# A change to a kernel

A Trainium2 kernel in Tile for eight cores. Each change is traced through the code before it is run; then its result is given, and at the end why.

## The inputs

From the reference program:

~~~python
kernel_name = 'mk_conv_seq_d1_conv_nchw256_3f3193'
~~~

The reference program's inputs, by name, type and shape, before any split over the cores:

~~~text
x: bfloat16 [32, 256, 28, 28]
L0_conv_w_conv1: bfloat16 [256, 256, 4, 3]
L0_conv_w_center: bfloat16 [256, 256, 1, 1]
L0_conv_b_center: bfloat16 [256]
L0_conv_gamma: bfloat16 [256]
L0_conv_beta: bfloat16 [256]
~~~

## The kernel

This version passes the check below. Lines that stand in the diff are not repeated here, as marked.

~~~python
import ml_dtypes
import numpy as np
from concourse import mybir, bass
from concourse.libnrt import PhysicalAddress
from concourse.replica_groups import get_dma_mask_from_physical, logical_to_physical_core_id
BF = mybir.dt.bfloat16
F32 = mybir.dt.float32
ALU = mybir.AluOpType
ACTF = mybir.ActivationFunctionType
ENG = mybir.EngineType
AXX = mybir.AxisListType.X
EPS = 1e-5
NI = 4
HW = 784
def input_shard_spec():
    return {"x": (("core_a", "core_b", "hbm"), None, None, None)}
TAPS = [(-1, 1.0), (1, 1.0), (2, 1.0), (4, 1.0), (5, 1.0), (0, 1 / 2), (3, 1 / 2),
        (7, 1 / 11), (10, 1 / 11), (8, 1 / 11), (11, 1 / 11), (6, 1 / 14), (9, 1 / 14)]
VALID = [(0, 28, 0, 28), (0, 27, 0, 28), (0, 27, 1, 28), (1, 28, 0, 28), (1, 28, 0, 27),
         (0, 28, 0, 27), (0, 28, 1, 28),
# ... lines 21 to 144 stand in the diff
                    return wt[o][bi][:, 2 * (t - a) + ct, c0:c0 + n]
        def add(o_, a_, b_):
            nc.vector.tensor_tensor(o_, a_, b_, ALU.add)
        def rows(t):
# ... lines 149 to 161 stand in the diff
        def pool_image(i):
            X = rows(xc[i][:])
# ... lines 164 to 181 stand in the diff
                dy, dx = SHIFT[t]
                return xc[i][:, ct].rearrange("p (r c) -> p r c", c=28)[:, r0 + dy:r1 + dy, c0 + dx:c1 + dx]
            if t == 5:
                return v2[i][:, ct, r0 + 1:r1 + 1, c0 + 1:c1 + 1]
            if t == 6:
                return v2[i][:, ct, r0:r1, c0 - 1:c1 - 1]
            if t == 8:
                return b32[i][:, ct, r0 - a + 2:r1 - a + 2, 1:29]
            if t == 10:
# ... lines 191 to 242 stand in the diff
                m, e2, var, a, nm, sh = (tot[:, q:q + 1] for q in range(6))
                gamma, beta, bias = (par[:, g, q:q + 1] for q in range(3))
                nc.vector.scalar_tensor_tensor(var, m, m, e2, ALU.mult, ALU.subtract, reverse1=True)
                nc.vector.scalar_tensor_tensor(nm, m, bias, bias, ALU.add, ALU.subtract, reverse1=True)
                nc.vector.tensor_scalar(var, var, 0.0, EPS, ALU.max, ALU.add)
                nc.scalar.activation(var, var, ACTF.Sqrt)
                nc.vector.reciprocal(var, var)
# ... lines 250 to 286 stand in the diff
                for arm in tc.SwitchCoreId([ENG.Pool, ENG.SP], n=128):
# ... lines 288 to 430 stand in the diff
~~~

## The check

Each version is built for the chip and then run in the instruction-level simulator with its race detector on. The run must end, and the outputs must be finite and agree with the reference within bounds. A version can fail by a data race, a semaphore race, a deadlock, NaN or inf, wrong values, a read of memory that it has not written, or a refusal by the build. The simulator fills memory that was never written with NaN and refuses most reads of bytes that still belong to an earlier tile. Tile gives a tile its slot at its first write; tiles of one tag take their slots in the order in which the code first writes them, while other ready work may be reordered; a deadlock over slots is found when the kernel is built.

## Change 1, to the kernel above

~~~diff
--- before.py
+++ after.py
@@ -21,124 +21,125 @@
          (0, 26, 0, 28), (2, 28, 0, 28), (0, 27, 2, 28), (1, 28, 0, 26), (0, 28, 0, 26), (0, 28, 2, 28)]
 SHIFT = [(0, 0), (1, 0), (1, -1), (-1, 0), (-1, 1)]
 WBATCH = [(0, 1), (1, 5), (5, 7), (7, 11), (11, 13)]
-ORDER = [0, 1, 2, 3, 4, 5, 6, 7, 8, 9, 10, 11, 12]
-GROUPS = [(0, 128, 1), (128, 64, 2), (192, 32, 4), (224, 32, 4)]
+L0A, L0B, L1A, L1B = [0, 1, 2, 3, 4], [5, 6], [7, 9, 11], [8, 10, 12]
+ORDER = L0A + L0B + L1A + L1B
+GROUPS = [(0, 64, 2), (64, 64, 2), (128, 64, 2), (192, 32, 4), (224, 32, 4)]
+NEAR, FAR = ((1, 1), (4, 2)), ((2, 2), (6, 2))
 def kernel(tc, ins, outs):
     nc = tc.nc
     x = ins["x"].rearrange("i c h w -> c i (h w)")
-    w1 = ins["L0_conv_w_conv1"]
+    xi = ins["x"].rearrange("i c h w -> i c (h w)")
+    w1 = ins["L0_conv_w_conv1"].rearrange("o c h w -> o c (h w)")
     wc = ins["L0_conv_w_center"]
     out = outs[0].rearrange("i c h w -> i c (h w)")
-    ident_np = np.eye(128, dtype=np.float32)
-    sel_np = np.zeros((128, 3, 128), np.float32)
+    sel_np = np.zeros((128, 2, 128), np.float32)
     p = np.arange(128)
-    for k, (m, wgt) in enumerate([(128, 1 / 8), (64, 1 / 16), (32, 1 / 32)]):
+    for k, (m, wgt) in enumerate([(64, 1 / 16), (32, 1 / 32)]):
         sel_np[:, k, :] = ((p[:, None] % m) == (p[None, :] % m)) * wgt
-    ident_d = nc.inline_tensor(ident_np.astype(ml_dtypes.bfloat16))
-    sel_d = nc.inline_tensor(sel_np.reshape(128, 384))
+    ident_d = nc.inline_tensor(np.eye(128, dtype=np.float32).astype(ml_dtypes.bfloat16))
+    sel_d = nc.inline_tensor(sel_np.reshape(128, 256))
     with (
         tc.sbuf_pool(name="sb", bufs=1) as pool,
-        tc.sbuf_pool(name="rot", bufs=2) as rot,
         tc.psum_pool(name="ps", bufs=1) as pp,
         tc.tile_pool(name="dr", bufs=1, space=bass.MemoryType.DRAM) as dpool,
     ):
         xc = [pool.tile([128, 2, HW], BF, name=f"xc{i}") for i in range(NI)]
         v2 = [pool.tile([128, 2, 29, 28], BF, name=f"v2_{i}") for i in range(NI)]
         S = [[pool.tile([128, 2, VALID[t][1] - VALID[t][0], VALID[t][3] - VALID[t][2]], BF, name=f"s{t}_{i}")
-              for i in range(NI)] for t in (7, 9, 11)]
-        b32 = [pool.tile([128, 2, 33, 32], BF, name=f"b32_{i}") for i in range(NI)]
-        b33 = [pool.tile([128, 2, 30, 32], BF, name=f"b33_{i}") for i in range(NI)]
-        b34 = [pool.tile([128, 2, 31, 32], BF, name=f"b34_{i}") for i in range(NI)]
-        arena = pool.tile([128, 18944], BF, name="arena")
+              for i in range(NI)] for t in L1A]
+        b32 = [pool.tile([128, 2, 33, 30], BF, name=f"b32_{i}") for i in range(NI)]
+        b33 = [pool.tile([128, 2, 30, 30], BF, name=f"b33_{i}") for i in range(NI)]
+        b34 = [pool.tile([128, 2, 31, 30], BF, name=f"b34_{i}") for i in range(NI)]
+        RX, RXD = 7 * 2 * HW, 8 * HW
+        arena = pool.tile([128, RX + RXD + 2], BF, name="arena")
         used = [0]
         def carve(*shape):
             n = int(np.prod(shape))
             v = arena[:, used[0]:used[0] + n]
             used[0] += n
+            assert used[0] <= RX + RXD
             if len(shape) == 3:
                 v = v.rearrange("p (a b c) -> p a b c", a=shape[0], b=shape[1])
             elif len(shape) == 2:
                 v = v.rearrange("p (a b) -> p a b", a=shape[0])
             return v
-        h2s = [carve(2, 36, 32) for k in range(2)]
-        h5s = [carve(2, 36, 32) for k in range(2)]
-        h3 = carve(2, 36, 32)
-        wr = [carve(128, 12) for ct in range(2)]
-        wraw = [wr, wr]
+        h2s = [carve(2, 37, 30) for k in range(2)]
+        h5s = [carve(2, 32, 30) for k in range(2)]
+        h3 = carve(2, 32, 30)
+        wraw = carve(256, 12)
         wcr = carve(2, 256)
-        wt = [[carve(2 * (b - a), 128) for (a, b) in WBATCH],
-              [pool.tile([128, 2 * (b - a), 128], BF, name=f"wt1_{a}")[:] for (a, b) in WBATCH]]
         warm = carve(512)
-        rxA = arena[:, 0:7 * 2 * HW].rearrange("p (s i f) -> p s i f", s=7, i=2)
-        rxD = arena[:, 7 * 2 * HW:7 * 2 * HW + 8 * HW].rearrange("p (s f) -> p s f", s=8)
+        rx = arena[:, 0:RX].rearrange("p (s q f) -> p s q f", s=7, q=2)
+        rxD = arena[:, RX:RX + RXD].rearrange("p (s f) -> p s f", s=8)
+        wt = [[pool.tile([128, 2 * (b - a), 128], BF, name=f"wt{o}_{a}") for (a, b) in WBATCH] for o in range(2)]
+        ident = pool.tile([128, 128], BF, name="ident")
+        sel = pool.tile([128, 2, 128], F32, name="sel")
+        ones8 = pool.tile([8, 1], F32, name="ones8")
+        zero_t = pool.tile([1, 1], F32, name="zero_t")
+        prm = pool.tile([3, 256], BF, name="prm")
+        prmx = pool.tile([3, 5, 128], BF, name="prmx")
+        par = pool.tile([128, 5, 3], F32, name="par")
+        held = [pool.tile([128, 392], F32, name=f"held{k}") for k in range(2)]
+        res = [pool.tile([128, 2, HW], BF, name=f"res{g}") for g in range(3)] + [pool.tile([128, 1, HW], BF, name="res3")]
         resD = pool.tile([128, 8, HW], BF, name="resD")
         mvD = pool.tile([128, 8, 2], F32, name="mvD")
-        ident = pool.tile([128, 128], BF, name="ident")
-        sel = pool.tile([128, 3, 128], F32, name="sel")
-        ones8 = pool.tile([8, 1], F32, name="ones8")
-        zero_t = pool.tile([128, 1], F32, name="zero_t")
-        convA = pool.tile([128, NI, HW], BF, name="convA")
-        prm = pool.tile([3, 256], BF, name="prm")
-        prmx = pool.tile([3, 4, 128], BF, name="prmx")
-        par = pool.tile([128, 4, 3], F32, name="par")
-        ys = [convA, pool.tile([128, 2, HW], BF, name="y1"), pool.tile([128, 1, HW], BF, name="y2")]
-        res = [None, pool.tile([128, 2, HW], BF, name="res1"), pool.tile([128, 1, HW], BF, name="res2"), resD]
-        rs = [pool.tile([8, 256], F32, name=f"rs{g}") for g in range(3)]
-        recvA = dpool.tile([8, 128, 2, HW], BF, name="recvA")
-        recv = [None] + [dpool.tile([8, 128, 4 // GROUPS[g][2], HW], BF, name=f"recv{g}") for g in (1, 2)]
-        fence = dpool.tile([1, 2], F32, name="fence")
-        def load_x(eng, i):
-            eng.dma_start(out=xc[i][:], in_=x[:, i, :].rearrange("(k p) f -> p k f", p=128))
-        nc.sync.dma_start(out=ident[:], in_=nc_const(nc, ident_d))
-        load_x(nc.sync, 0)
-        nc.scalar.dma_start(out=wcr[:], in_=wc.rearrange("(o p) c h w -> p o (c h w)", p=128))
-        w1r = w1.rearrange("o c h w -> o c (h w)")
-        for ct in range(2):
-            nc.sync.dma_start(out=wraw[0][ct], in_=w1r[0:128, ct * 128:ct * 128 + 128, :])
-        for i in range(1, NI):
-            load_x(nc.sync, i)
+        ys = [pool.tile([128, 2, HW], BF, name=f"y{g}") for g in range(2)]
+        ys += [ys[0], pool.tile([128, 1, HW], BF, name="y3")]
+        rs = [pool.tile([8, 256], F32, name=f"rs{g}") for g in range(4)]
+        recv1 = dpool.tile([8, 2, 128, HW], BF, name="recv1")
+        recv3 = dpool.tile([8, 128, HW], BF, name="recv3")
+        def load_x(i):
+            nc.sync.dma_start(out=xc[i][:], in_=x[:, i, :].rearrange("(k p) f -> p k f", p=128))
+        def load_w(a, n):
+            nc.sync.dma_start(out=wraw[a % 128:a % 128 + n], in_=w1[a:a + n])
+        nc.sync.dma_start(out=ident[:], in_=ident_d[:, :])
+        nc.scalar.dma_start(out=wcr, in_=wc.rearrange("(o p) c h w -> p o (c h w)", p=128))
+        load_x(0)
+        load_w(0, 64)
+        load_x(1)
+        load_w(64, 64)
+        load_x(2)
+        load_x(3)
         for i in (2, 3):
             nc.sync.dma_start(out=v2[i][:, :, 0:28, :].rearrange("p k r c -> p k (r c)"),
                               in_=x[:, i, :].rearrange("(k p) f -> p k f", p=128))
         def late_loads():
-            for ct in range(2):
-                nc.sync.dma_start(out=wraw[1][ct], in_=w1r[128:256, ct * 128:ct * 128 + 128, :])
+            load_w(128, 128)
             for k, nm in enumerate(("gamma", "beta", "b_center")):
                 nc.sync.dma_start(out=prm[k:k + 1, :], in_=ins["L0_conv_" + nm].rearrange("(a c) -> a c", a=1))
-            nc.sync.dma_start(out=sel[:].rearrange("p a b -> p (a b)"), in_=nc_const(nc, sel_d))
-            for pr in range(2):
-                nc.sync.dma_start(out=res[1][:, pr, :], in_=ins["x"][2 * pr:2 * pr + 2, 128:192].rearrange("i c h w -> i c (h w)"))
-            for g in (2, 3):
-                c0 = GROUPS[g][0]
-                nc.sync.dma_start(out=res[g][:, 0, :], in_=ins["x"][:, c0:c0 + 32].rearrange("i c h w -> i c (h w)"))
+            nc.sync.dma_start(out=sel[:].rearrange("p a b -> p (a b)"), in_=sel_d[:, :])
+            for g, (c0, n, par_imgs) in enumerate(GROUPS):
+                for q in range(4 // par_imgs):
+                    dst = resD[:, 0, :] if g == 4 else res[g][:, q, :]
+                    nc.sync.dma_start(out=dst, in_=xi[par_imgs * q:par_imgs * (q + 1), c0:c0 + n])
         nc.vector.memset(warm, 0.0)
         nc.vector.memset(ones8[:], 1.0)
         nc.vector.memset(zero_t[:], 0.0)
         for k in range(2):
-            nc.vector.memset(h2s[k], 0.0)
-        nc.vector.memset(h3[:, :, 3:4, 0:30], 0.0)
-        nc.vector.memset(h3[:, :, 32:34, 0:30], 0.0)
-        def borders(i):
-            if i < 2:
-                nc.gpsimd.memset(h5s[i][:, :, 2:4, :], 0.0)
-                nc.gpsimd.memset(h5s[i][:, :, 32:34, :], 0.0)
-                nc.gpsimd.memset(h5s[i][:, :, 4:32, 28:32], 0.0)
-            nc.gpsimd.memset(b32[i][:, :, 0:2, :], 0.0)
-            nc.gpsimd.memset(b32[i][:, :, 31:33, :], 0.0)
-            nc.gpsimd.memset(b32[i][:, :, 2:31, 30:32], 0.0)
-            nc.gpsimd.memset(b33[i][:, :, :, 30:32], 0.0)
-            nc.gpsimd.memset(b34[i][:, :, :, 30:32], 0.0)
-        def prep_weights(o):
-            for bi, (a, b) in enumerate(WBATCH):
-                pt = pp.tile([128, 1024], BF, name="wps", tag="conv", bufs=7)
-                n = 0
+            nc.vector.memset(h2s[k][:, :, 0:4, :], 0.0)
+            nc.vector.memset(h2s[k][:, :, 32:37, :], 0.0)
+            nc.vector.memset(h2s[k][:, :, 4:32, 0:1], 0.0)
+            nc.vector.memset(h5s[k][:, :, 0:2, :], 0.0)
+            nc.vector.memset(h5s[k][:, :, 30:32, :], 0.0)
+            nc.vector.memset(h5s[k][:, :, 2:30, 28:30], 0.0)
+        nc.vector.memset(h3[:, :, 1:2, :], 0.0)
+        nc.vector.memset(h3[:, :, 30:32, :], 0.0)
+        for i in range(NI):
+            nc.vector.memset(b32[i][:, :, 0:2, :], 0.0)
+            nc.vector.memset(b32[i][:, :, 31:33, :], 0.0)
+        def prep_weights(o, p0, n, batches, tag):
+            for bi in batches:
+                a, b = WBATCH[bi]
+                pt = pp.tile([128, 1024], BF, name="wps", tag=tag, bufs=7 if tag == "conv" else 1)
+                k = 0
                 for t in range(a, b):
                     for ct in range(2):
                         bn = TAPS[t][0]
-                        src = wcr[:, o, ct * 128:ct * 128 + 128] if bn < 0 else wraw[o][ct][:, :, bn]
-                        nc.tensor.transpose(pt[:, n * 128:n * 128 + 128], src, ident[:])
-                        n += 1
-                nc.scalar.activation(wt[o][bi].rearrange("p a b -> p (a b)"), pt[:, 0:n * 128], ACTF.Copy, scale=TAPS[a][1])
+                        src = wcr[p0:p0 + n, o, ct * 128:ct * 128 + 128] if bn < 0 else wraw[p0:p0 + n, ct * 128:ct * 128 + 128, bn]
+                        nc.tensor.transpose(pt[:, k * n:k * n + n], src, ident[p0:p0 + n, p0:p0 + n])
+                        k += 1
+                nc.scalar.activation(wt[o][bi][:, :, p0:p0 + n], pt[:, 0:k * n].rearrange("p (a b) -> p a b", b=n),
+                                     ACTF.Copy, scale=TAPS[a][1])
         def wblk(o, t, ct, c0, n):
             for bi, (a, b) in enumerate(WBATCH):
                 if a <= t < b:
@@ -149,13 +150,15 @@
             return t.rearrange("p k (r c) -> p k r c", c=28)
         def flat(t, a, n):
             return t.rearrange("p k r c -> p k (r c)")[:, :, a:a + n]
+        def accumulate(dst, src):
+            nc.gpsimd.dma_start(out=dst, in_=src, accum_op=ALU.add)
         def pair_rows(i):
             src = rows(xc[i][:])
             if i < 2:
                 nc.gpsimd.tensor_tensor(v2[i][:, :, 1:28, :], src[:, :, 0:27, :], src[:, :, 1:28, :], ALU.add)
                 nc.gpsimd.tensor_copy(v2[i][:, :, 0:29:28, :], src[:, :, 0:28:27, :])
             else:
-                nc.gpsimd.dma_start(out=flat(v2[i][:], 28, 756), in_=xc[i][:, :, 0:756], accum_op=ALU.add)
+                accumulate(flat(v2[i][:], 28, 756), xc[i][:, :, 0:756])
                 nc.gpsimd.tensor_copy(v2[i][:, :, 28, :], src[:, :, 27, :])
         def edges(i):
             nc.scalar.activation(h2s[i % 2][:, :, 4:32, 1:30:28], rows(xc[i][:])[:, :, :, 0:28:27], ACTF.Copy)
@@ -164,18 +167,19 @@
             h2, h5 = h2s[i % 2], h5s[i % 2]
             B2, B3, B4 = b32[i], b33[i], b34[i]
             add(h2[:, :, 4:32, 2:29], X[:, :, :, 0:27], X[:, :, :, 1:28])
-            add(h3[:, :, 4:32, 0:28], h2[:, :, 4:32, 0:28], X)
-            nc.vector.tensor_copy(h3[:, :, 4:32, 28:30], h2[:, :, 4:32, 28:30])
-            add(h5[:, :, 4:32, 0:28], h2[:, :, 4:32, 0:28], h3[:, :, 4:32, 2:30])
-            add(B2[:, :, 2:31, 0:30], h3[:, :, 3:32, 0:30], h3[:, :, 4:33, 0:30])
-            nc.gpsimd.tensor_tensor(S[0][i][:], B2[:, :, 5:31, 1:29], h5[:, :, 8:34, 0:28], ALU.add)
-            add(B3[:, :, :, 0:30], B2[:, :, 1:31, 0:30], h3[:, :, 4:34, 0:30])
-            add(B4[:, :, :, 0:30], B2[:, :, 0:31, 0:30], B2[:, :, 2:33, 0:30])
+            add(h3[:, :, 2:30, 0:28], h2[:, :, 4:32, 0:28], X)
+            nc.vector.tensor_copy(h3[:, :, 2:30, 28:30], h2[:, :, 4:32, 28:30])
+            add(h5[:, :, 2:30, 0:28], h2[:, :, 4:32, 0:28], h3[:, :, 2:30, 2:30])
+            add(B2[:, :, 2:31, :], h3[:, :, 1:30, :], h3[:, :, 2:31, :])
+            nc.gpsimd.tensor_tensor(S[0][i][:], B2[:, :, 5:31, 1:29], h5[:, :, 6:32, 0:28], ALU.add)
+            add(B3[:], B2[:, :, 1:31, :], h3[:, :, 2:32, :])
+            add(B4[:], B2[:, :, 0:31, :], B2[:, :, 2:33, :])
             add(S[1][i][:], B3[:, :, 3:30, 0:26], h2[:, :, 8:35, 0:26])
-            add(S[2][i][:], B4[:, :, 3:31, 4:30], h2[:, :, 8:36, 5:31])
-            nc.gpsimd.dma_start(out=flat(B2[:], 2 * 32 + 1, 25 * 32 + 28), in_=flat(h5, 2 * 32, 25 * 32 + 28), accum_op=ALU.add)
-            nc.gpsimd.dma_start(out=flat(B3[:], 4, 26 * 32 + 26), in_=flat(h2, 32 + 5, 26 * 32 + 26), accum_op=ALU.add)
-            nc.gpsimd.dma_start(out=flat(B4[:], 0, 27 * 32 + 26), in_=flat(h2, 0, 27 * 32 + 26), accum_op=ALU.add)
+            late = flat(h2, 8 * 30 + 5, 28 * 30).rearrange("p k (r c) -> p k r c", c=30)[:, :, :, 0:26]
+            add(S[2][i][:], B4[:, :, 3:31, 4:30], late)
+            accumulate(flat(B2[:], 2 * 30 + 1, 25 * 30 + 28), flat(h5, 0, 25 * 30 + 28))
+            accumulate(flat(B3[:], 4, 26 * 30 + 26), flat(h2, 30 + 5, 26 * 30 + 26))
+            accumulate(flat(B4[:], 0, 27 * 30 + 26), flat(h2, 0, 27 * 30 + 26))
         def moving(t, ct, i, r0, r1):
             a, b, c0, c1 = VALID[t]
             if t < 5:
@@ -191,52 +195,58 @@
                 return b33[i][:, ct, r0 - a:r1 - a, 4:30]
             if t == 12:
                 return b34[i][:, ct, r0 - a:r1 - a, 0:26]
-            return S[(t - 7) // 2][i][:, ct, r0 - a:r1 - a, :]
-        def new_tile():
+            return S[L1A.index(t)][i][:, ct, r0 - a:r1 - a, :]
+        def conv_tile():
             return pp.tile([128, 512], F32, name="cps", tag="conv", bufs=7)
-        def conv_taps(ps, g, imgs, h, taps):
+        def stat_tile():
+            return pp.tile([128, 512], F32, name="sps", tag="stat", bufs=1)
+        def conv_taps(ps, g, q, h, taps, js=None):
             c0, n, par_imgs = GROUPS[g]
             for t in taps:
                 a, b, x0, x1 = VALID[t]
                 r0, r1 = max(a, 14 * h), min(b, 14 * h + 14)
                 for ct in range(2):
-                    for j, i in enumerate(imgs):
+                    for j in js or range(par_imgs):
                         o_ = ps[j * n:(j + 1) * n, 0:392].rearrange("p (r c) -> p r c", c=28)[:, r0 - 14 * h:r1 - 14 * h, x0:x1]
-                        kw = {} if n == 128 else dict(tile_position=(0, j * n))
-                        nc.tensor.matmul(o_, lhsT=wblk(c0 // 128, t, ct, c0 % 128, n), rhs=moving(t, ct, i, r0, r1),
-                                         start=(t == 0 and ct == 0), stop=(t == ORDER[-1] and ct == 1), **kw)
-        groups = [list(range(8))]
+                        nc.tensor.matmul(o_, lhsT=wblk(c0 // 128, t, ct, c0 % 128, n), rhs=moving(t, ct, q * par_imgs + j, r0, r1),
+                                         start=(t == ORDER[0] and ct == 0), stop=(t == ORDER[-1] and ct == 1),
+                                         tile_position=(0, j * n))
         with tc.manual_schedule(engines={ENG.PE, ENG.DVE, ENG.Activation, ENG.Pool, ENG.SP}), tc.collective(
-                replica_groups=groups, sems=10,
-                shared_outs=[r[:] for r in rs] + [rxA, rxD, resD[:], mvD[:], recvA[:], recv[1][:], recv[2][:]]) as cc:
-            sem_stats, sem_A, sem_data = cc.sems[0:3], cc.sems[3:5], {1: cc.sems[5], 2: cc.sems[6]}
-            sem_res, sem_mvD, sem_rawD = cc.sems[7:10]
+                replica_groups=[list(range(8))], sems=15,
+                shared_outs=[r[:] for r in rs] + [arena[:, RX + RXD:], resD[:], mvD[:], recv1[:], recv3[:]]) as cc:
+            sem_stats = cc.sems[0:4]
+            sem_data = [cc.sems[4:6], cc.sems[6:8], cc.sems[8:10], cc.sems[10:12]]
+            sem_res, sem_mvD, sem_rawD = cc.sems[12:15]
             def to_rank0(arm, dst, src, sem):
                 r = arm.logical % 8
                 home = PhysicalAddress.from_phys(logical_to_physical_core_id(arm.logical - r))
                 m = get_dma_mask_from_physical(arm.pa.phys, home.phys)
                 cc.remote_dma(dst, src, remote_sem=sem, pid=home.pnc, routing_id=home.rid, dma_engine_mask=m)
-            def arrivals(arm, sem, times, acquire):
+            def arrivals(arm, sem, runs, times, acquire):
                 tot = 0
-                for r in range(1, 8):
-                    m = get_dma_mask_from_physical(logical_to_physical_core_id(arm.logical + r), arm.pa.phys)
-                    tot += bin(m).count("1")
+                for r, n in runs:
+                    for k in range(r, r + n):
+                        m = get_dma_mask_from_physical(logical_to_physical_core_id(arm.logical + k), arm.pa.phys)
+                        tot += bin(m).count("1")
                 cc.wait_inc(sem, times * tot, acquire=acquire)
             def moments(mv, st):
                 nc.vector.bn_aggr(mv, st[:].rearrange("p a b -> p (a b)"))
                 nc.vector.scalar_tensor_tensor(mv[:, 1:2], mv[:, 0:1], mv[:, 0:1], mv[:, 1:2], ALU.mult, ALU.add)
-            def send_stats(g, st):
+            def send_stats(g):
                 mv = pool.tile([128, 2], F32, name=f"mv{g}")
-                moments(mv[:], st)
-                pr = pp.tile([128, 512], F32, name="sps", tag="stat", bufs=1)
-                k = min(g, 2)
+                moments(mv[:], stats[g])
+                pr = stat_tile()
                 for q in range(2):
-                    nc.tensor.matmul(pr[0:1, q * 128:q * 128 + 128], lhsT=mv[:, q:q + 1], rhs=sel[:, k, :], start=True, stop=True)
+                    nc.tensor.matmul(pr[0:1, q * 128:q * 128 + 128], lhsT=mv[:, q:q + 1], rhs=sel[:, g // 3, :], start=True, stop=True)
                 row = pool.tile([1, 256], F32, name=f"row{g}")
                 nc.scalar.activation(row[:], pr[0:1, 0:256], ACTF.Copy)
                 inc = cc.remote_dma_broadcast_einops(rs[g][:], row[:], remote_sem=sem_stats[g], repeat="R p f -> S (R p) f")
                 cc.wait_inc(sem_stats[g], inc, acquire=[rs[g][:]])
-                return row
+            def totals(g):
+                pt = stat_tile()
+                for q in range(2):
+                    nc.tensor.matmul(pt[:, q:q + 1], lhsT=rs[g][:, q * 128:q * 128 + 128], rhs=ones8[:], start=True, stop=True)
+                return pt
             def coefficients(g, pt):
                 tot = pool.tile([128, 8], F32, name=f"tot{g}")
                 nc.vector.tensor_copy(tot[:, 0:2], pt[:, 0:2])
@@ -250,37 +260,6 @@
                 nc.vector.tensor_tensor(a, var, gamma, ALU.mult)
                 nc.vector.scalar_tensor_tensor(sh, nm, a, beta, ALU.mult, ALU.add)
                 return a, sh
-            def totals(g):
-                pt = pp.tile([128, 512], F32, name="sps2", tag="stat", bufs=1)
-                for q in range(2):
-                    nc.tensor.matmul(pt[:, q:q + 1], lhsT=rs[g][:, q * 128:q * 128 + 128], rhs=ones8[:], start=True, stop=True)
-                return pt
-            def epilogue(g, a, sh, k, src, resid):
-                z = rot.tile([128, 392], F32, name="z", bufs=3)
-                nc.vector.scalar_tensor_tensor(z[:], src, a, resid, ALU.mult, ALU.add)
-                dst = ys[g][:].rearrange("p i f -> p (i f)")[:, k * 392:(k + 1) * 392]
-                nc.scalar.activation(dst, z[:], ACTF.Relu, bias=sh)
-            def deliver_A(h):
-                for arm in tc.SwitchCoreId([ENG.Pool, ENG.SP], n=128):
-                    r = arm.logical % 8
-                    if r == 0:
-                        cc.wait_entry_barrier(synchronizes=[])
-                        nc.sync.dma_start(out=out[2 * h:2 * h + 2, 0:128, :].rearrange("i c f -> c i f"),
-                                          in_=convA[:, 2 * h:2 * h + 2, :])
-                        arrivals(arm, sem_A[h], 1, [recvA[:]] if h else [rxA])
-                        if h == 0:
-                            out_A(0)
-                    else:
-                        to_rank0(arm, recvA[r] if h else rxA[:, r - 1], convA[:, 2 * h:2 * h + 2, :], sem_A[h])
-            def out_A(h):
-                for s in range(1, 8):
-                    nc.sync.dma_start(out=out[4 * s + 2 * h:4 * s + 2 * h + 2, 0:128, :].rearrange("i c f -> c i f"),
-                                      in_=recvA[s] if h else rxA[:, s - 1])
-            def out_A_rest(row):
-                for arm in tc.SwitchCoreId([ENG.SP], n=128):
-                    if arm.logical % 8 == 0:
-                        nc.sync.dma_start(out=fence[:], in_=row[:, 0:2])
-                        out_A(1)
             def deliver(g):
                 c0, n, par_imgs = GROUPS[g]
                 nj = 4 // par_imgs
@@ -288,143 +267,165 @@
                     r = arm.logical % 8
                     if r == 0:
                         cc.wait_entry_barrier(synchronizes=[])
-                        for q in range(nj):
-                            nc.sync.dma_start(out=out[par_imgs * q:par_imgs * (q + 1), c0:c0 + n, :], in_=ys[g][:, q, :])
-                        arrivals(arm, sem_data[g], 1, [recv[g][:]])
-                        for q in range(nj):
-                            for i in range(par_imgs):
-                                k = q * par_imgs + i
-                                nc.sync.dma_start(
-                                    out=out[4 + k:32:4, c0:c0 + n, :].rearrange("s c f -> c s f"),
-                                    in_=recv[g][1:8, i * n:(i + 1) * n, q, :].rearrange("s c f -> c s f"))
+                        for i in range(par_imgs):
+                            nc.sync.dma_start(out=out[i:4:par_imgs, c0:c0 + n, :].rearrange("q c f -> c q f"),
+                                              in_=ys[g][i * n:(i + 1) * n, :, :])
+                        for k, runs in enumerate((NEAR, FAR)):
+                            if g == 1:
+                                acq = [recv1[s:s + m] for s, m in runs]
+                            elif g == 3:
+                                acq = [recv3[s:s + m] for s, m in runs]
+                            else:
+                                acq = [rx[:, s - 1:s + m - 1] for s, m in runs]
+                            arrivals(arm, sem_data[g][k], runs, 1, acq)
+                            for s, m in runs:
+                                if g in (1, 3):
+                                    src = recv1[s:s + m].rearrange("s q (i c) f -> c (s q i) f", c=n) if g == 1 else \
+                                        recv3[s:s + m].rearrange("s (i c) f -> c (s i) f", c=n)
+                                    nc.sync.dma_start(out=out[4 * s:4 * (s + m), c0:c0 + n, :].rearrange("m c f -> c m f"), in_=src)
+                                else:
+                                    for i in range(par_imgs):
+                                        nc.sync.dma_start(
+                                            out=out[4 * s + i:4 * (s + m):par_imgs, c0:c0 + n, :].rearrange("m c f -> c m f"),
+                                            in_=rx[i * n:(i + 1) * n, s - 1:s + m - 1].rearrange("c s q f -> c (s q) f"))
                     else:
-                        to_rank0(arm, recv[g][r], ys[g][:], sem_data[g])
+                        dst = recv1[r].rearrange("q p f -> p q f") if g == 1 else recv3[r] if g == 3 else rx[:, r - 1]
+                        far = any(s <= r < s + m for s, m in FAR)
+                        to_rank0(arm, dst, ys[g][:] if nj > 1 else ys[g][:, 0, :], sem_data[g][int(far)])
             def send_to_rank0(*sends):
                 for arm in tc.SwitchCoreId([ENG.Pool], n=128):
                     r = arm.logical % 8
                     if r:
                         for dst, src, sem in sends:
                             to_rank0(arm, dst(r), src, sem)
-            def finish_D(srcs):
-                c0, n, par_imgs = GROUPS[3]
+            def close(g):
+                a, sh = coefficients(g, totals(g))
+                dst = ys[g][:].rearrange("p i f -> p (i f)")
+                resid = res[g][:].rearrange("p i f -> p (i f)")
+                for k, src in enumerate(srcs[g]):
+                    s_ = slice(k * 392, (k + 1) * 392)
+                    nc.vector.scalar_tensor_tensor(src, src, a, resid[:, s_], ALU.mult, ALU.add)
+                    nc.scalar.activation(dst[:, s_], src, ACTF.Relu, bias=sh)
+                deliver(g)
+            def finish_last():
+                c0, n, par_imgs = GROUPS[4]
                 tot = pool.tile([128, 2], F32, name="totD")
-                pt = pp.tile([128, 512], F32, name="sps3", tag="stat", bufs=1)
+                pt = stat_tile()
                 z = [xc[k][:].rearrange("p k f -> p (k f)").bitcast(F32) for k in range(4)]
+                everyone = NEAR + FAR
                 for arm in tc.SwitchCoreId([ENG.Pool, ENG.SP, ENG.DVE, ENG.Activation, ENG.PE], n=128):
                     if arm.logical % 8:
                         continue
                     cc.wait_entry_barrier(synchronizes=[])
-                    arrivals(arm, sem_res, 1, [resD[:, 1:8, :]])
-                    arrivals(arm, sem_mvD, 1, [mvD[:, 1:8, :]])
-                    arrivals(arm, sem_rawD, 2, [rxD[:, 1:8, :]])
+                    arrivals(arm, sem_res, everyone, 1, [resD[:, 1:8, :]])
+                    arrivals(arm, sem_mvD, everyone, 1, [mvD[:, 1:8, :]])
+                    arrivals(arm, sem_rawD, everyone, 2, [rxD[:, 1:8, :]])
                     nc.vector.tensor_reduce(tot[:], mvD[:].rearrange("p r q -> p q r"), AXX, ALU.add)
-                    nc.tensor.matmul(pt[:, 0:2], lhsT=sel[:, 2, :], rhs=tot[:], start=True, stop=True)
-                    a, sh = coefficients(3, pt)
+                    nc.tensor.matmul(pt[:, 0:2], lhsT=sel[:, 1, :], rhs=tot[:], start=True, stop=True)
+                    a, sh = coefficients(4, pt)
                     for s in range(8):
                         nc.vector.scalar_tensor_tensor(z[s % 4], rxD[:, s, :], a, resD[:, s, :], ALU.mult, ALU.add)
                         nc.scalar.activation(rxD[:, s, :], z[s % 4], ACTF.Relu, bias=sh)
                         nc.sync.dma_start(out=out[4 * s:4 * s + 4, c0:c0 + n, :], in_=rxD[:, s, :])
-            wps = pp.tile([128, 512], F32, name="wps0", tag="stat", bufs=1)
-            for _ in range(10):
+            stats = {g: pool.tile([128, 2 * (4 // GROUPS[g][2]), 6], F32, name=f"st{g}") for g in range(5)}
+            srcs = {g: [] for g in range(5)}
+            act0 = pool.tile([1, 1], F32, name="act0")
+            nc.scalar.activation(act0[:], zero_t[:], ACTF.Sqrt)
+            wps = stat_tile()
+            for _ in range(8):
                 nc.tensor.matmul(wps[:], lhsT=warm[:, 0:128], rhs=warm, start=True, stop=True)
-            act0 = pool.tile([1, 1], F32, name="act0")
-            nc.scalar.activation(act0[:], zero_t[0:1, :], ACTF.Sqrt)
-            borders(0)
+            prep_weights(0, 0, 64, [0], "conv")
+            edges(0)
             pair_rows(0)
-            edges(0)
-            prep_weights(0)
-            late_loads()
+            pool_image(0)
+            pair_rows(1)
             edges(1)
-            pair_rows(1)
-            pool_image(0)
+            tiles0, tiles1 = [None] * 4, [None] * 4
+            QH = [(0, 0), (0, 1), (1, 0), (1, 1)]
+            prep_rest = [1, 2, 3, 4]
+            prep_weights(0, 0, 64, prep_rest, "conv")
+            tiles1[0], tiles1[1] = conv_tile(), conv_tile()
+            tiles0 = [conv_tile() for _ in range(4)]
+            tiles1[2] = conv_tile()
+            for k in (0, 1):
+                conv_taps(tiles0[k], 0, *QH[k], L0A)
+            for k in (0, 1):
+                conv_taps(tiles0[k], 0, *QH[k], L0B)
+            prep_weights(0, 64, 64, [0], "stat")
+            for k in (2, 3):
+                conv_taps(tiles0[k], 0, *QH[k], L0A)
+                prep_weights(0, 64, 64, [k - 1], "stat")
             pair_rows(2)
             pair_rows(3)
-            borders(1)
-            L0, L1 = ORDER[:7], ORDER[7:]
-            A = {}
-            for i, h in ((0, 0), (0, 1), (1, 0), (1, 1)):
-                A[i, h] = new_tile()
-                conv_taps(A[i, h], 0, [i], h, L0)
-            prep_weights(1)
-            for i, h in ((2, 0), (2, 1), (3, 0)):
-                A[i, h] = new_tile()
-                conv_taps(A[i, h], 0, [i], h, L0)
+            for k in (2, 3):
+                conv_taps(tiles0[k], 0, *QH[k], L0B)
+                prep_weights(0, 64, 64, [k + 1], "stat")
+            late_loads()
             pool_image(1)
-            borders(2)
             edges(2)
             pool_image(2)
-            borders(3)
             edges(3)
             pool_image(3)
+            for k in (0, 1, 2):
+                conv_taps(tiles1[k], 1, *QH[k], L0A + L0B)
+                prep_weights(1, 0, 128, [[0, 2], [1], [3]][k], "stat")
             for g, (c0, n, reps) in enumerate(GROUPS):
                 for j in range(reps):
                     nc.scalar.activation(prmx[:, g, j * n:(j + 1) * n], prm[:, c0:c0 + n], ACTF.Copy)
-            ppar = pp.tile([128, 512], F32, name="ppar", tag="stat", bufs=1)
-            for g in range(4):
-                nc.tensor.matmul(ppar[:, 3 * g:3 * g + 3], lhsT=prmx[:, g, :], rhs=ident[0:3, 0:3], start=True, stop=True)
-            nc.scalar.activation(par[:].rearrange("p a b -> p (a b)"), ppar[:, 0:12], ACTF.Copy)
-            def finish_A(i, h):
-                conv_taps(A[i, h], 0, [i], h, L1)
-                nc.scalar.activation(convA[:, i, 392 * h:392 * h + 392], A[i, h][:, 0:392], ACTF.Copy)
-            finish_A(0, 0)
-            finish_A(0, 1)
-            A[3, 1] = new_tile()
-            conv_taps(A[3, 1], 0, [3], 1, L0)
-            finish_A(1, 0)
-            finish_A(1, 1)
+            def finish(g, k, ps):
+                nc.vector.bn_stats(stats[g][:, k, :], ps)
+                srcs[g].append(ps)
+            for k in (0, 1):
+                conv_taps(tiles0[k], 0, *QH[k], L1A + L1B)
+                finish(0, k, tiles0[k][:, 0:392])
+                if k == 0:
+                    prep_weights(1, 0, 128, [4], "stat")
+                else:
+                    ppar = stat_tile()
+                    for g in range(5):
+                        nc.tensor.matmul(ppar[:, 3 * g:3 * g + 3], lhsT=prmx[:, g, :], rhs=ident[0:3, 0:3], start=True, stop=True)
+                    nc.scalar.activation(par[:].rearrange("p a b -> p (a b)"), ppar[:, 0:15], ACTF.Copy)
             send_to_rank0((lambda r: resD[:, r, :], resD[:, 0, :], sem_res))
-            stA = pool.tile([128, 8, 6], F32, name="stA")
-            for i in (2, 3):
-                for h in range(2):
-                    finish_A(i, h)
-            for i in range(NI):
-                for h in range(2):
-                    nc.vector.bn_stats(stA[:, 2 * i + h, :], convA[:, i, 392 * h:392 * h + 392])
-            def close(g):
-                a, sh = coefficients(g, totals(g))
-                for k, src in enumerate(srcs[g]):
-                    if g == 0:
-                        i, h = k // 2, k % 2
-                        resid = xc[i][:, 0, 392 * h:392 * h + 392]
+            for k in (0, 1):
+                conv_taps(tiles1[k], 1, *QH[k], L1A + L1B)
+                nc.scalar.activation(held[k][:], tiles1[k][:, 0:392], ACTF.Copy)
+                if k == 0:
+                    for taps in (L1A, L1B):
+                        for m in (2, 3):
+                            conv_taps(tiles0[m], 0, *QH[m], taps)
+                    for m in (2, 3):
+                        finish(0, m, tiles0[m][:, 0:392])
+            send_stats(0)
+            for k in (0, 1):
+                finish(1, k, held[k][:])
+            conv_taps(tiles1[2], 1, *QH[2], L1A + L1B)
+            finish(1, 2, tiles1[2][:, 0:392])
+            tiles1[3] = conv_tile()
+            conv_taps(tiles1[3], 1, *QH[3], ORDER)
+            finish(1, 3, tiles1[3][:, 0:392])
+            close(0)
+            for g in range(2, 5):
+                for k in range(2 * (4 // GROUPS[g][2])):
+                    q, h = k // 2, k % 2
+                    ps = conv_tile()
+                    if k == 0:
+                        conv_taps(ps, g, q, h, ORDER[:4])
+                        if g == 3:
+                            nc.gpsimd.memset(rx, 0.0)
+                        send_stats(g - 1)
+                        conv_taps(ps, g, q, h, ORDER[4:])
+                    elif k == 1:
+                        conv_taps(ps, g, q, h, ORDER[:8])
+                        close(g - 1)
+                        conv_taps(ps, g, q, h, ORDER[8:])
                     else:
-                        resid = res[g][:].rearrange("p i f -> p (i f)")[:, k * 392:(k + 1) * 392]
-                    epilogue(g, a, sh, k, src, resid)
-                    if g == 0 and k % 4 == 3:
-                        deliver_A(k // 4)
-                if g:
-                    deliver(g)
-            srcs = {0: [convA[:, i, 392 * h:392 * h + 392] for i in range(NI) for h in range(2)]}
-            stats = {0: stA}
-            for g in range(1, 4):
-                c0, n, par_imgs = GROUPS[g]
-                nj = 4 // par_imgs
-                srcs[g] = []
-                stats[g] = pool.tile([128, 2 * nj, 6], F32, name=f"st{g}")
-                for k in range(2 * nj):
-                    q, h = k // 2, k % 2
-                    imgs = list(range(q * par_imgs, (q + 1) * par_imgs))
-                    ps = new_tile()
-                    if k == 0:
-                        conv_taps(ps, g, imgs, h, ORDER[:4])
-                        row = send_stats(g - 1, stats[g - 1])
-                        if g == 2:
-                            out_A_rest(row)
-                        conv_taps(ps, g, imgs, h, ORDER[4:])
-                    elif k == 1:
-                        conv_taps(ps, g, imgs, h, ORDER[:8])
-                        close(g - 1)
-                        conv_taps(ps, g, imgs, h, ORDER[8:])
-                    else:
-                        conv_taps(ps, g, imgs, h, ORDER)
-                    nc.vector.bn_stats(stats[g][:, k, :], ps[:, 0:392])
-                    srcs[g].append(ps[:, 0:392])
-                    if g == 3:
+                        conv_taps(ps, g, q, h, ORDER)
+                    finish(g, k, ps[:, 0:392])
+                    if g == 4:
                         if k == 1:
-                            moments(mvD[:, 0, :], stats[3])
+                            moments(mvD[:, 0, :], stats[4])
                             send_to_rank0((lambda r: mvD[:, r, :], mvD[:, 0, :], sem_mvD))
                         piece = slice(392 * k, 392 * k + 392)
                         nc.scalar.activation(rxD[:, 0, piece], ps[:, 0:392], ACTF.Copy)
                         send_to_rank0((lambda r: rxD[:, r, piece], rxD[:, 0, piece], sem_rawD))
-            finish_D(srcs[3])
-def nc_const(nc, t):
-    return t[:, :]
+            finish_last()
~~~

### Trace

1. Hunks, in order.
   - Constants: `ORDER` becomes 0..6, 7, 9, 11, 8, 10, 12. There are five `GROUPS`, and `NEAR`/`FAR` is a rank split.
   - Tiles: `b32/b33/b34` get pitch 30. The arena is re-carved with `rx`, `rxD` and a 2-element tail. `wt` leaves the arena. `held`, `ys[2] = ys[0]`, `recv1` and `recv3` are new.
   - Loads and memsets change, and `prep_weights` works in 64-channel halves for o = 0, under tag `conv` or `stat`.
   - `pool_image`: row offsets and pitch change.
   - `conv_taps`: `tile_position` always given.
   - Collective: 15 semaphores, and `shared_outs` holds the arena tail instead of rxA and rxD.
   - `deliver`: two arrival semaphores per group, and `rx` used by groups 0 and 2.
   - `close` works in place.
   - Main schedule reordered, with `nc.gpsimd.memset(rx, 0.0)` at g == 3.

2. Arena. RX = 7·2·784 = 10976 and RXD = 6272, together 17248. Carves: h2s 2·2220 = 4440, h5s to 8280, h3 to 10200, wraw to 13272, wcr to 13784, warm to 14296. The assert holds. `rx` overlays h2s, h5s, h3 and wraw's first 776 elements; `rxD` overlays the rest of wraw, wcr and part of warm.

3. SBUF bytes per partition: xc 12544, v2 12992, S 34528, b tiles 45120, arena 34500, wt 13312, held 3136, res 10976, resD 12544, ys 7840, rs 4096, rows 4096, and about 5000 for the small tiles. That is about 200700 against roughly 208 KiB (212992). It fits by more than 5 KiB.

4. Is any pooling byte unwritten or misplaced at pitch 30? h2 rows 0..3 and 32..36 are zero, column 0 is zero, columns 2..28 come from the add, and 1 and 29 from `edges`. All 30 columns exist. h3 rows 2..29 are data; rows 1, 30 and 31 are zero. B2 rows 2..30 read h3 rows 1..30. B3 reads h3 2..31. Row 0 of h3 is never read.

5. Old slices reached column 30 of h2, a zero pad that is gone. `late = flat(h2, 8 * 30 + 5, 28 * 30)` reaches column 30 as column 0 of the next row, which is zero. Its end is 245 + 840 = 1085 ≤ 1110. The last row touches row 36 column 0, zeroed by `h2s[k][:, :, 32:37, :]`. `accumulate(flat(B3[:], 4, ...), flat(h2, 30 + 5, ...))` gives destination columns 4..29 source columns 5..30, and 30 wraps onto a zero. The wrapped destination columns 0..3 are not read by tap 10 (`4:30`). For B2, h5 columns 28 and 29 are zero, so the wrap adds nothing. h5 moved up two rows, and `h5s[6:32]` matches the old 8:34. The values hold.

6. Weights. With n = 64, `pt[:, k*n:k*n+n]` gets a transpose of 64 partitions, and `ident[p0:p0+n, p0:p0+n]` matches the start partition. For p0 = 64 the row tile starts at partition 64, one of the legal starts. Output pairs are even and aligned. Batch (1,5) fills 8·64 = 512 bf16; for o = 1, 8·128 = 1024, one bank. `load_w(128, 128)` in `late_loads` comes after all five p0 = 64 batches, and the o = 1 batches [0,2],[1],[3],[4] come after it and before their use in g = 2.

7. PSUM slots, 7 conv plus 1 stat. Five weight tiles pass through `conv` and are released by ACT copies. First writes then come as tiles0[0..3], tiles1[0..2]: seven live. tiles1[3] needs one; the `held` copies of tiles1[0] and [1] free two and precede it. g = 2 opens with one slot free, and `close(0)`, earlier in order, frees four. g = 2 to 4 never exceed 6. Each stat tile is read by ACT or DVE before the next is written, in program order. No slot cycle appears.

8. Flags. `start=(t == ORDER[0] and ct == 0)` with j in separate quadrants (0–63, 64–127, or 32 each): the zero region in the Trainium skill's PSUM page is bank × written quadrants, so no j clears another's bits. Stop is tap 12. Interleaved tiles have separate banks. `scalar_tensor_tensor(src, src, a, resid)` has one PSUM tensor input and a 4-byte PSUM output, which is legal.

9. Order of producers: v2[2] and v2[3] are written before L0B of k = 2, 3; all four pool images precede the first L1 tap. Statistics: `sel[:, g // 3]` is 1/16 for n = 64 (8 cores × 2) and 1/32 for n = 32. Both match.

10. Delivery. NEAR gives ranks 1, 4, 5 and FAR 2, 3, 6, 7; the sender picks `int(far)`, the same split. Each semaphore pair serves one group, so no increment is shared. 4 + 8 + 3 = 15. For g = 0 the image is 2q + i: `out[4*s+i:4*(s+m):2]` against `(s q)`. For g = 1, `(s q i)` has strides 2·128, 128 and 64 rows, which merge. g = 3 has `(s i)`, n = 32. Shapes agree.

11. Can a peer's group 0 write reach rank 0's `rx` while h2 or wraw is in use? The peer sends after `close(0)`, which needs rank 0's row of rs[0]. That row depends on stats[0] of all four tiles, hence on taps 7..12 of all images, hence on every accumulate and add that read h2, h3 and h5. The o = 1 transposes precede on PE, and `pr` takes the stat slot after them. The data chain closes it. `rxD` is written by peers only after `close(2)`, later still.

12. Can a peer's group 2 write overtake rank 0's output DMAs of group 0 from `rx`? Peers wait for rs[2] from rank 0. The memset of rx stands before `send_stats(g - 1)` with g = 3; as a write after those reads it waits for the DMAs to finish, and Pool follows code order, so a broadcast issued from Pool comes after that wait. Which engine issues the broadcast is not printed.

13. Does the memset itself finish before those peer writes? The row does not depend on it; only Pool order does. The GPSIMD page warns that consecutive Pool instructions are no barrier between the cores, so a strict detector could flag it. Yet the peers' write also needs the broadcast, `totals`, `coefficients` and epilogue. This remains the exposed spot.

14. `ys[2] = ys[0]`: close(2) overwrites the source of group 0's sends; the tile dependency on those reads covers it if remote sends carry a local completion, which is not printed. Whether `rx` may be a destination with only the arena tail in `shared_outs` is not printed either; the tail does belong to the same tile.

15. Weighing: geometry, slots, semaphores and indices close. The riskiest access is the second use of `rx` by group 2, closed by `nc.gpsimd.memset(rx, 0.0)` before `send_stats(2)`. If that order does not count, the first failure would be a data race on `rx`. The forecast is a pass.

Verdict before the run: it passes the check (chance of passing: 64 in 100).

### Result

The version failed with a data race.

~~~text
concourse.bass_interp.WorkerRaceCondition: Worker process crashed during simulation: 1 (exit code 1)
Worker 1 raised bass_rust.RaceCondition: Multi-core race on arena_136: prior op issued by core 0, current op issued by core 1 (detected on core 0)
WRITE(arena_136) without proper synchronization with prior op WRITE(arena_136) which is core 0 Pool instruction #30, but this WRITE is only synchronized with core 0 Pool instructions through #26.
Prior Instruction I-1867 :  PL Memset wait:S[DMASW0_88]>=32 out=[dt.bfloat16@arena_136_set:[[17250, 128], [1, 10976]]] mode=Const constant=0  update:S[Pool_88]++1 layer=timed_kernel
Current Instruction I-2054 :  PL RemoteDMAHostgenTriggerAnt wait:S[monotonic_255]>=R[Pool_monotonic_255_cnt] out=[dt.bfloat16@arena_136_set:[[17250, 128], [1, 1568]]] in=[dt.bfloat16@y0_162_set:[[1568, 128], [1, 1568]]] local_sem_update=SyncUpdate(sync_type='semaphore', id=139, ant_name='DMAHOSTGEN3_88', update_mode='sem-add-imm', update_value=16, update_reg=None) dma_engine_masks=[65535] alu_ops=[0] n_srcs=[1] n_dsts=[1] dst_core_ids=[4] dst_routing_ids=[0] dst_write_sems=[109] dst_write_sem_names=['collective_8_88'] src_core_ids=[256] src_read_sems=[256] src_read_sem_names=['']  layer=timed_ [cut]
Prior Instruction Traceback:
File "kernel.py", line 414, in kernel
nc.gpsimd.memset(rx, 0.0)
Current Instruction Traceback:
File "kernel.py", line 419, in kernel
close(g - 1)
File "kernel.py", line 309, in close
deliver(g)
File "kernel.py", line 294, in deliver
to_rank0(arm, dst, ys[g][:] if nj > 1 else ys[g][:, 0, :], sem_data[g][int(far)])
File "kernel.py", line 224, in to_rank0
~~~

## Trying a fix

Step 13 found this exposed spot: core 0's Pool memset of `rx` is #30, while core 1's group 2 write in `deliver` is synchronized only through #26. Issuing it on DVE before `moments` puts its completion into the chain behind `row2`.

~~~diff
--- before.py
+++ after.py
@@ -412,5 +412,5 @@
                         conv_taps(ps, g, q, h, ORDER[:4])
                         if g == 3:
-                            nc.gpsimd.memset(rx, 0.0)
+                            nc.vector.memset(rx, 0.0)
                         send_stats(g - 1)
                         conv_taps(ps, g, q, h, ORDER[4:])
~~~

The DVE memset waits for group 0's output reads, and the PE matmul that waits for the later `moments` result therefore follows it; ACT, the broadcast and each peer's send follow PE. No bytes or slots are added. DVE now waits for group 0 arrivals, but those sends need only earlier statistics, so no cycle appears. The remaining risk is another remote reuse, on `rxD` or `y0`, that the first race hid. Chance of passing: 81 in 100.

The patched version passed the check.

The pass confirms that the memset on DVE supplies the missing order, and that no other fault the check can see was hidden on `rxD` or `y0`; the patched version was not run on a chip. The patch cures the fault. Its price is that DVE, with `moments` for group 2 and all that follows it there, now waits for group 0's output reads. The message that lets peers write has to follow those reads in any correct version that reuses `rx`. A DRAM receive buffer for group 2, like `recv1`, would avoid the reuse.

## Why change 1 failed

The rule rests on the message: standing earlier in Pool's code is not a completion that a remote writer has waited for. What counts is that the memset has completed before the message that lets peers write. In the patched version it has, because the row in that message comes from `moments`, which follows the memset on DVE. Before the change no receive buffer was used twice: `rxA` and `recvA` took one half of group 0 each, `recv[1]` and `recv[2]` took groups 1 and 2, and `rxD` took group 3.

On a chip only the checker objects, as far as the printed lines show: the peer's write follows the broadcast, totals, coefficients and epilogue, long after the memset (not run).

The trace in hindsight. Step 13 reached the exact pair: "The row does not depend on it; only Pool order does." It then let the case go with "Yet the peers' write also needs the broadcast, `totals`, `coefficients` and epilogue". Each of those links follows the row, and none of them waits for the memset, so a longer chain adds time and no order.

Step 12 had leaned on "Pool follows code order", which covers issue, while the engine that issues the broadcast was conceded to be unprinted. Step 15 then named the memset itself as the closing line. Listing the inputs of `row` in `send_stats`, namely `mv`, `sel` and `pr`, would have shown that no operand comes from `rx`.

Step 2 has a slip: `rxD` spans elements 10976 to 17248 and `warm` ends at 14296, so it covers all of `warm`, not part. Step 7 has another: "Each stat tile is read by ACT or DVE before the next is written" does not hold for the warm-up tile `wps`, which nothing reads; this did no harm. The reuse of `ys[0]` that step 14 left open stands in the patched version too, which passed.

To carry over. When a receive buffer in SBUF is used a second time, check that the last local reads and writes of it are complete before the very message that lets peers write: by data, by a semaphore wait, or, for an engine's own compute, through a later compute instruction of the same in-order engine whose completion the message waits for. Standing earlier in the code than the broadcast is not enough.
